# A change to a kernel

A Trainium2 kernel in raw Bass. Each change is traced through the code before it is run; then its result is given, and at the end why.

## The inputs

From the reference program:

~~~python
kernel_name = 'mk_conv_preact_d1_conv_nchw256_r4_c3fd2f'
_drawn_inputs = setup_inputs
def setup_inputs(seed: int=0):
    np.random.seed(seed)
    _w = jnp.asarray
    def _rec_inputs():
        import jax
        import jax.numpy as jnp
        _gk = jax.random.key(seed)
        x = -0.0001732 + 1 * jax.random.normal(jax.random.fold_in(_gk, 1), (8, 64, 48, 48), jnp.float32)
        return x
    x = _rec_inputs()
    def _L0_conv_setup():
        import jax, jax.numpy as jnp
        import numpy as np
        B, IN_C, OUT_C, K, S, H, W = (8, 64, 64, 3, 8, 48, 48)
        key = jax.random.key(seed)
        k1, k2, k3, k4, k5 = jax.random.split(key, 5)
        fan_in = IN_C * K * K
        return {'x': jax.random.normal(k1, (B, IN_C, H, W), jnp.float32), 'coupler_w': jax.random.normal(k2, (S, IN_C, 1, 1), jnp.float32) * 0.05, 'coupler_b': jax.random.normal(k3, (S,), jnp.float32) * 0.05, 'weight': jax.random.normal(k4, (OUT_C, IN_C, S, K, K), jnp.float32) * (1.0 / np.sqrt(fan_in)), 'bias': jax.random.normal(k5, (OUT_C,), jnp.float32) * 0.05}
    _L0_conv_all = _L0_conv_setup()
    _L0_conv_in = {k: v for k, v in _L0_conv_all.items() if k in ('coupler_w', 'coupler_b', 'weight', 'bias')}
    del _L0_conv_all
    return {'x': x, 'L0_conv_coupler_w': _L0_conv_in['coupler_w'], 'L0_conv_coupler_b': _L0_conv_in['coupler_b'], 'L0_conv_weight': _L0_conv_in['weight'], 'L0_conv_bias': _L0_conv_in['bias']}
def setup_inputs(seed=0):
    import zlib
    import numpy as np
    out = dict(_drawn_inputs(seed))
    spreads = {}
    factors = {'L0_conv_coupler_b': 3.982}
    for name, (base, spread) in spreads.items():
        noise = np.random.default_rng([zlib.crc32(name.encode()), seed]).standard_normal(out[name].shape)
        drawn = base * np.exp(spread * noise) if base else spread * noise
        out[name] = jnp.asarray(drawn.astype(out[name].dtype))
    for name, factor in factors.items():
        out[name] = (out[name] * factor).astype(out[name].dtype)
    return out
~~~

## The kernel

This version passes the check below. Parts that the changes do not touch are left out, as marked.

~~~python
from contextlib import ExitStack
from concourse import mybir
F32 = mybir.dt.float32
F16 = mybir.dt.float16
I32 = mybir.dt.int32
ALU = mybir.AluOpType
ACT = mybir.ActivationFunctionType
AX = mybir.AxisListType
P = 128
IMAGES, C, H, W = 8, 64, 48, 48
SETS, K = 8, 3
HW = H * W
ROUNDS = IMAGES // 2
PW = W // 2
PAIRS = H * PW
TPI = PAIRS // P
TILES = 2 * TPI
PADDED = (H + 2) * PW
N = SETS * C
POINTS = (1, 2, 0, 3)
NP = len(POINTS)
CHUNK = 384
CHUNKS = HW // CHUNK
LOADS = 3
EPS = 1e-5
# ... lines 26 to 32 stand in the diff
PIX = 2 * TILES
SOON = 6
SOON_PIX = 2 * SOON
LOOK = 2
SETS_OF_BANKS = 3
WARM_SMALL = 18
WARM_MORE = 3
W_STEPS = 8
# ... lines 41 to 46 stand in the diff
BIAS_FIRST_AT = (0, 0, 4, 5, 10, 13)
TAIL_PARTS = 2
# ... lines 49 to 62 stand in the diff
        def sem(name):
# ... lines 64 to 75 stand in the diff
        inverse = sb("inverse", [P, 2])
        scale = sb("scale", [P, 2])
        half_scale = sb("half_scale", [P, 2])
        minus_half_scale = sb("minus_half_scale", [P, 2])
        undo = sb("undo", [P, 2])
# ... lines 81 to 91 stand in the diff
        mean_var = sb("mean_var", [P, 2])
        x_sum = sb("x_sum", [P, 2])
# ... lines 94 to 110 left out
        v_head = sb("v_head", [P, NP, PADDED], F16)
        v_tail = sb("v_tail", [P, NP, PADDED], F16)
# ... lines 113 to 116 left out
        share = sb("share", [P, PIX])
# ... lines 118 to 126 stand in the diff
        quarter = sb("quarter", [P, 2, SETS // 4, C])
        mixed = sb("mixed", [P, 2, C])
        x_res = [sb(f"x_res{b}", [P, TPI, 2, C]) for b in range(2)]
# ... lines 130 to 133 left out
        y_out = [sb(f"y_out{b}", [P, TPI, 2, C]) for b in range(2)]
# ... lines 135 to 142 stand in the diff
        consts_loaded = sem("consts_loaded")
        w_loaded = [sem(f"w_loaded{r}") for r in range(K)]
        ready = sem("ready")
# ... lines 146 to 159 stand in the diff
        x_ahead = sem("x_ahead")
# ... lines 161 to 167 left out
        bounds_set = sem("bounds_set")
        scale_ready = sem("scale_ready")
        v_done = sem("v_done")
        v_first = [sem(f"v_first{k}") for k in range(NP)]
        v_scaled = sem("v_scaled")
        edge_done = sem("edge_done")
        h_done = sem("h_done")
        t_done = sem("t_done")
        h_first = sem("h_first")
        h_zero = sem("h_zero")
        t_first = sem("t_first")
# ... lines 179 to 185 stand in the diff
        exp_rest = sem("exp_rest")
# ... lines 187 to 189 left out
        ops_in = [[sem(f"ops_in{b}_{g}") for g in range(2)] for b in range(2)]
        m1_done = sem("m1_done")
        m2_done = sem("m2_done")
        m1_copied = sem("m1_copied")
        seeded = sem("seeded")
        y_done = sem("y_done")
        even_done = sem("even_done")
        negated = sem("negated")
# ... lines 198 to 208 left out
        stored = [sem(f"stored{b}") for b in range(2)]
# ... lines 210 to 217 left out
        def point_operands(k, rows=slice(0, H)):
# ... lines 219 to 224 left out
        def x_part(m, k):
            cols = slice(k * (HW // LOADS), (k + 1) * (HW // LOADS))
            return x_raw[:, cols], x_pair[m, :, cols]
        block = ctx.enter_context(nc.Block())
        @block.sync
        def _(sp):
            def wait(signal, value):
# ... lines 232 to 285 stand in the diff
                sp.dma_start(out_v[ROUNDS - 1, 1, :, TPI - 1, :],
                             y_out[1][:, TPI - 1, :, :].rearrange("p a c -> p (a c)")).then_inc(stored[1], 16)
            def store(b, n, t0, t1):
                wait(out_done, n * TILES + b * TPI + t1 + 1)
                sp.dma_start(out_v[n, b, :, t0:t1, :],
                             y_out[b][:, t0:t1, :, :].rearrange("p t a c -> p t (a c)")).then_inc(stored[b], 16)
            for k in range(LOADS):
                sp.dma_start(*x_part(0, k)).then_inc(x_loaded[k], 16)
# ... lines 294 to 304 stand in the diff
            def round_(n, more):
                wait(half_done, n * TILES + SETS_OF_BANKS)
                wait(out_done, n * TILES + 1)
# ... lines 308 to 328 left out
        def _(pe):
# ... lines 330 to 338 left out
            def logits(m):
                pe.wait_ge(h_done, m * NP + 2)
                pe.wait_ge(t_done, m * NP + 2)
                lg = logit_ps.rearrange("p (b t a s) -> p t a b s", b=2, t=TPI, a=2)
                for t in range(TPI):
                    at = slice(PW + t * P, PW + (t + 1) * P)
                    parts = [(v, k, c) for k in range(2) for v, c in ((v_head, 0), (v_head, 1), (v_tail, 0))]
                    for n, (v, k, c) in enumerate(parts):
# ... lines 347 to 430 stand in the diff
                    if i < TILES - 2 and not (begin and i == 0):
                        first_points(i + 2, n, begin and i + 2 == FIRST_TILES)
                    elif i >= TILES - 2 and more:
                        first_points(i + 2 - TILES, n + 1)
# ... lines 435 to 438 left out
            def warm_small(count):
                for k in range(count):
                    nc.tensor.matmul(w_bank[:, 2 * P:3 * P], ones[:, :], ones[:, :], start=True, stop=True)
            pe.wait_ge(ready, 1)
# ... lines 443 to 471 stand in the diff
            round_(ROUNDS - 1, False)
            pe.wait_ge(xb_done, ROUNDS * 2 * BIAS_PARTS)
            for k in range(0, SETS, 2):
                pe.wait_ge(last_steps[0], k + 2)
                last = nc.tensor.matmul(w_bank[:, 0:2 * C], eye_mat, last_prod[:, k:k + 2, :].rearrange("p s c -> p (s c)"),
# ... lines 477 to 482 left out
        def _(act):
# ... lines 484 to 494 left out
            def scaled_point(m, k):
                act.wait_ge(scale_ready, m + 1)
                act.wait_ge(v_done, (m - 1) * NP + k + 1)
                if k >= 2:
                    act.wait_ge(edge_done, m * 2 + k - 1)
                act.activation(v_pts[:, k, :], v_pts[:, k, :], ACT.Identity, bias=shift[:, 0:1] if k == 0 else 0.0,
                               scale=norm_scale[:, 0:1]).then_inc(v_scaled, 1)
# ... lines 502 to 512 stand in the diff
                act.activation(v_head[:, k, PW:PW + PAIRS], v_pts[:, k, :], ACT.Copy).then_inc(h_done, 1)
            def first_heads(k, part):
# ... lines 515 to 518 left out
                lo, hi = ((0, FIRST_PAIRS), (FIRST_PAIRS, PAIRS))[part]
                if part == 1:
                    act.wait_ge(h_done, k)
# ... lines 522 to 584 left out
            def copy_m1(i, n):
                act.wait_ge(m1_done, n * TILES + i + 1)
                act.wait_ge(seeded, n * 2 * TILES + 2 * i + 2)
                act.activation(m1_sb[:, i % LOOK, :], pair[i % SETS_OF_BANKS][:, 0, :], ACT.Copy) \
                    .then_inc(m1_copied, SEEDED + 1 if isinstance(n, int) and n == 0 and i == SEEDED else 1)
# ... lines 590 to 598 left out
            def round_(n, more, ahead, copied=0):
                for i in range(TILES):
# ... lines 601 to 620 left out
                    if ahead and i == LOAD_AT:
# ... lines 622 to 637 stand in the diff
                act.activation(cw_pts[:, 0, 0, :], cw_pair, ACT.Copy, scale=minus_half_scale[:, 1:2]).then_inc(c_heads, 1)
            def bound_of(r):
# ... lines 640 to 682 stand in the diff
            round_(0, True, True, 3)
# ... lines 684 to 687 left out
        def _(dve):
# ... lines 689 to 766 left out
            def seed(i, n, pixels=(0, 1)):
                plus, minus = (pair[i % SETS_OF_BANKS][:, a, :] for a in range(2))
                m1 = m1_sb[:, i % LOOK, :]
                if 0 in pixels:
                    dve.wait_ge(m2_done, n * TILES + i + 1)
                    dve.wait_ge(m1_copied, n * TILES + i + 1)
                    dve.tensor_tensor(plus, minus, m1, ALU.add).then_inc(seeded, 1)
                if 1 in pixels:
                    dve.tensor_tensor(minus, m1, minus, ALU.subtract).then_inc(seeded, 1)
# ... lines 776 to 827 left out
            def round_(n, more, begin=False):
                for i in range(TILES):
# ... lines 830 to 876 left out
                    if i + 2 < TILES:
                        seed(i + 2, n)
                    elif more:
                        seed(i + 2 - TILES, n + 1)
                if more:
# ... lines 882 to 913 stand in the diff
                dve.scalar_tensor_tensor(cw_pts[:, 1, 1:3, :], cw_two, half_scale[:, 1:2], cw_pts[:, 0, 1:3, :],
                                         ALU.mult, ALU.subtract)
                dve.scalar_tensor_tensor(cw_pts[:, 1, 0, :], cw_pair, minus_half_scale[:, 1:2], cw_pts[:, 0, 0, :],
                                         ALU.mult, ALU.subtract).then_inc(c_tails, 1)
            def first_input_point(part):
                rows = (slice(0, FIRST_ROWS), slice(FIRST_ROWS, H))[part]
# ... lines 920 to 923 left out
            def first_head(k):
                dve.wait_ge(v_first[k], (1, 2)[k])
                dve.tensor_scalar(v_head[:, k, PW:PW + FIRST_PAIRS], v_pts[:, k, 0:FIRST_PAIRS], norm_scale[:, 0:1], None,
                                  ALU.mult).then_inc(h_zero, 1)
            def input_tails_of(k, part, nth=0):
                lo, hi = ((0, FIRST_PAIRS), (FIRST_PAIRS, PAIRS))[part]
                if part == 0:
                    dve.wait_ge(h_zero if k < 2 else h_first, k + 1 if k < 2 else k - 1)
                else:
                    dve.wait_ge(h_done, nth)
                dve.scalar_tensor_tensor(v_tail[:, k, PW + lo:PW + hi], v_pts[:, k, lo:hi], norm_scale[:, 0:1],
                                         v_head[:, k, PW + lo:PW + hi], ALU.mult, ALU.subtract) \
# ... lines 936 to 942 stand in the diff
                                  ALU.bitwise_and).then_inc(w_chain, 1)
                dve.wait_ge(w_chain, 3)
                dve.reciprocal(inverse[:, :], magnitude[:, :]).then_inc(w_chain, 1)
                dve.wait_ge(w_chain, 4)
                for dst, by in ((half_scale, W_TOP / 2), (scale, W_TOP), (minus_half_scale, -W_TOP / 2)):
# ... lines 948 to 954 stand in the diff
            aggregate(0)
            dve.wait_ge(consts_loaded, 16)
            dve.tensor_reduce(w_max[:, 1:2], cw_pair, axis=AX.X, op=ALU.max,
                              apply_absolute_value=True).then_inc(w_chain, 1)
            group_variance(0)
            dve.tensor_scalar(twice_mean[:, :], group_ps[:, 0:1], 2.0, None, ALU.mult).then_inc(prep, 1)
# ... lines 961 to 963 left out
                first_head(k)
# ... lines 965 to 987 stand in the diff
            add_up(0, 0)
# ... lines 989 to 998 left out
        def _(pool):
            def inverse_deviation(m):
                pool.wait_ge(prep, m * PREP_CHAIN + 5)
                pool.tensor_tensor(rstd[:, :], var_eps[:, :], minus_half[:, :], ALU.pow).then_inc(rstd_done, 1)
# ... lines 1003 to 1013 stand in the diff
                for part in range(TAIL_PARTS):
                    lo, hi = part * (PAIRS // TAIL_PARTS), (part + 1) * (PAIRS // TAIL_PARTS)
                    last = pool.tensor_tensor(v_tail[:, k, PW + lo:PW + hi], v_pts[:, k, lo:hi],
                                              v_head[:, k, PW + lo:PW + hi], ALU.subtract)
                last.then_inc(t_done, 1)
            def input_point(m, k):
                pool.wait_ge(x_ahead, m * 16)
                pool.wait_ge(x_moments, m * 4)
                pool.wait_ge(t_done, m * NP - NP + 2 * (k // 2) + 2)
# ... lines 1023 to 1077 left out
            last.then_inc(ready, 1)
            pool.wait_ge(ready, 1)
            pool.memset(quarter[:, 0, 0, 0:1], 0.0).then_inc(half_used, LOOK)
            pool.memset(mixed[:, 0, 0:1], 0.0).then_inc(out_done, 1)
            for b in range(2):
                pool.memset(y_out[b][:, 0, 0, 0:1], 0.0).then_inc(stored[b], 16)
            for j in range(LOADS - 1):
                pool.wait_ge(x_loaded[j], 16)
# ... lines 1086 to 1102 stand in the diff
            for nth, k in enumerate((1, 0)):
                rest_head(k, nth)
            for k in range(2, NP):
                raw_point(k, LOADS - 1)
            def late_tails(k):
                pool.wait_ge(h_done, k + 1)
                pool.wait_ge(t_done, k)
                cols = slice(PW + FIRST_PAIRS, PW + PAIRS)
# ... lines 1111 to 1118 left out
            pool.wait_ge(consts_loaded, 16)
# ... lines 1120 to 1123 left out
def kernel(x, L0_conv_coupler_w, L0_conv_coupler_b, L0_conv_weight, L0_conv_bias):
    import numpy as np
    import concourse.bacc as bacc
    from concourse.bass_utils import run_bass_kernel_spmd
# ... lines 1128 to 1135 stand in the diff
    coupler = np.zeros((P, 2 * SETS), np.float32)
    for b in range(2):
# ... lines 1138 to 1149 stand in the diff
    nc = bacc.Bacc("TRN2", target_bir_lowering=False, num_devices=1)
    args = {name: nc.dram_tensor(name, a.shape, F32, kind="ExternalInput").ap() for name, a in host.items()}
    out = nc.dram_tensor("out", x_pix.shape, F32, kind="ExternalOutput").ap()
    program(nc, out=out, **args)
    got = run_bass_kernel_spmd(nc, [host], core_ids=[0]).results[0]["out"]
    return got.reshape(IMAGES, H, W, C).transpose(0, 3, 1, 2)
~~~

## The check

Each version is built for the chip and then run in the instruction-level simulator with its race detector on. The run must end, and the outputs must be finite and agree with the reference within bounds. A version can fail by a data race, a semaphore race, a deadlock, NaN or inf, wrong values, a read of memory that it has not written, or a refusal by the build. The simulator fills memory that was never written with NaN and refuses most reads of bytes that still belong to an earlier tile. The race detector takes semaphore waits and drains, with what follows from them, as order. Queue order serves between TensorE's matmuls and transposes, except in the row-tile case below; on another engine it does not order a compute instruction's write after an earlier compute instruction's read, whatever the distance. It also counts as data races, when nothing orders them, two engines on one PSUM bank and 32-partition quadrant, reads included; two matmuls from different row tiles of one tiling mode into one bank and quadrant; and two Pool instructions in which different Q7 cores both read or both write the same 16 partitions, the cores being counted from each operand's start partition. A wait on an engine's compute instruction covers its earlier compute instructions. Most reads of SBUF or PSUM bytes last written under another tensor's name are refused, padding included.

## Change 1, to the kernel above

~~~diff
--- before.py
+++ after.py
@@ -26,7 +26,6 @@
 X_SCALE = 512.0
 W_TOP = 2.0 ** 14
 TINY = 2.0 ** -100
-W_TAILS_OF_POINT = ((3, 3), (5, 5), (8, 8), (9, 9))
 FIRST_ROWS = 24
 FIRST_PAIRS = FIRST_ROWS * PW
 FIRST_TILES = 4
@@ -41,6 +40,7 @@
 SCALED_STEPS = 6
 PREP_CHAIN = 15
 F_PARTS = 4
+FIRST_PARTS = 2
 BIAS_TILES = 3
 BIAS_PARTS = TPI // BIAS_TILES
 BIAS_AT = (0, 0, 1, 2, 3, 4)
@@ -49,14 +49,14 @@
 SUMS_AT = (4, 4)
 SQUARES_AT = (5, 6)
 EVEN_TILES = 3
-SEEDED = 2
+SEEDED = 1
 NEG_COLS = (K - 1) * PW + SEEDED * P
 POINTS_AT = (5, 6, 7, 8)
 HEADS_AT = (9, 10, 12, 13)
 TAILS_TILE = (8, 9, 11, 12)
 EDGES_AT = 11
 LOAD_AT = 14
-def program(nc, x, x_pix, weight, weight_mix, constants, out):
+def program(nc, x, x_pix, weight, constants, out):
     with ExitStack() as ctx:
         def sb(name, shape, dt=F32):
             return ctx.enter_context(nc.sbuf_tensor(name, shape, dt))
@@ -64,12 +64,11 @@
             return ctx.enter_context(nc.semaphore(name))
         w_raw = sb("w_raw", [P, K, K, N])
         w_junk = sb("w_junk", [P, K, N])
-        w_mix = sb("w_mix", [P, 2, N])
-        w_mix_head = sb("w_mix_head", [P, 2, N], F16)
-        w_pt2 = sb("w_pt2", [P, K, N])
-        w_head = sb("w_head", [P, NP, K, N], F16)
-        w_tail = sb("w_tail", [P, NP, 2, N], F16)
-        w_max_part = sb("w_max_part", [P, K])
+        w_sum2 = sb("w_sum2", [P, N])
+        w_pt2 = sb("w_pt2", [P, N])
+        w_head = sb("w_head", [P, 2, K, N], F16)
+        w_tail = sb("w_tail", [P, 2, K, N], F16)
+        w_max_part = sb("w_max_part", [P, K + 1])
         w_max = sb("w_max", [P, 2])
         tiny = sb("tiny", [P, 2])
         magnitude = sb("magnitude", [P, 2])
@@ -81,11 +80,13 @@
         ones = sb("ones", [P, P])
         ones_exp = sb("ones_exp", [1, 1])
         cw_pts = sb("cw_pts", [P, 2, 3, 2 * SETS], F16)
-        consts = sb("consts", [P, 3 * P + 2 * SETS + SETS + C])
+        consts = sb("consts", [P, 3 * P + 2 * SETS + SETS + C + 1])
+        sign_mat = sb("sign_mat", [P, P])
         mean_mat, diff_mat, eye_mat = (consts[:, k * P:(k + 1) * P] for k in range(3))
         cw_pair = consts[:, 3 * P:3 * P + 2 * SETS]
         cb_all = consts[:, 3 * P + 2 * SETS:3 * P + 3 * SETS]
         bias_all = consts[:, 3 * P + 3 * SETS:3 * P + 3 * SETS + C]
+        sign = consts[:, 3 * P + 3 * SETS + C:3 * P + 3 * SETS + C + 1]
         minus_half = sb("minus_half", [P, 1])
         x_raw = sb("x_raw", [P, HW])
         stats = sb("stats", [P, CHUNKS, 6])
@@ -118,9 +119,8 @@
         mix = sb("mix", [P, PIX, SETS])
         sel_next = sb("sel_next", [P, PIX * (SETS + 1)])
         sel_now = sb("sel_now", [P, PIX * (SETS + 1)])
-        op = [sb(f"op{b}", [P, 2, NP, PADDED], F16) for b in range(2)]
+        op = [sb(f"op{b}", [P, 2, 2, PADDED], F16) for b in range(2)]
         op_neg = sb("op_neg", [P, 2, NEG_COLS], F16)
-        op_two = [sb(f"op_two{b}", [P, 2, PADDED], F16) for b in range(2)]
         m1_sb = sb("m1_sb", [P, LOOK, N])
         high = sb("high", [P, 2, SETS // 2, C])
         half = sb("half", [P, LOOK, 2, SETS // 2, C])
@@ -135,8 +135,7 @@
         pair = [ctx.enter_context(nc.psum_tensor(f"pair{s}", [P, 2, N], F32)) for s in range(SETS_OF_BANKS)]
         side = ctx.enter_context(nc.psum_tensor("side", [P, N], F32))
         w_bank = ctx.enter_context(nc.psum_tensor("w_bank", [P, N], F32))
-        w_outer = y_out[1][:, :, :, :].rearrange("p t a c -> p (t a c)")[:, 0:N]
-        w_pt1 = [pair[2][:, 0, :], pair[2][:, 1, :], w_bank[:, :]]
+        w_pts = [w_bank[:, :], pair[2][:, 1, :], w_pt2[:, :]]
         logit_ps = side[:, 0:PIX * SETS]
         group_ps = side[:, PIX * SETS:PIX * SETS + 3]
         bound_ps = side[:, PIX * SETS + 4:PIX * SETS + 6]
@@ -146,14 +145,13 @@
         w_bounds = sem("w_bounds")
         w_chain = sem("w_chain")
         w_added = sem("w_added")
-        w_point1 = sem("w_point1")
-        w_point2 = sem("w_point2")
+        w_added_up = sem("w_added_up")
         w_row2 = sem("w_row2")
-        w_heads = [sem(f"w_heads{k}") for k in range(NP)]
-        w_tails = sem("w_tails")
-        w_minus = sem("w_minus")
-        w_mix_loaded = sem("w_mix_loaded")
-        w_mix_heads = sem("w_mix_heads")
+        w_row2_outer = sem("w_row2_outer")
+        w_middle = sem("w_middle")
+        sign_made = sem("sign_made")
+        w_heads = [sem(f"w_heads{k}") for k in range(2)]
+        w_tails = [sem(f"w_tails{k}") for k in range(2)]
         c_heads = sem("c_heads")
         c_tails = sem("c_tails")
         x_loaded = [sem(f"x_loaded{k}") for k in range(LOADS)]
@@ -179,7 +177,6 @@
         late_scaled = sem("late_scaled")
         first_pt = [sem(f"first_pt{k}") for k in range(2)]
         first_late = sem("first_late")
-        rest_in = [sem(f"rest_in{g}") for g in range(2)]
         logit_done = sem("logit_done")
         exp_done = sem("exp_done")
         rest_steps = sem("rest_steps")
@@ -232,54 +229,26 @@
                 sp.wait_ge(signal, value)
                 sp.nop(nofuse=True)
             def fill_ops(b, g, m):
-                lo, pts = C * b, slice(2 * g, 2 * g + 2)
-                heads = v_head[lo:lo + C, pts, :]
-                wait(h_done, m * NP + 2 * g + 2)
-                sp.dma_start(op[b][0:C, :, pts, :], heads.unsqueeze(1).to_broadcast([C, 2, 2, PADDED])) \
-                    .then_inc(ops_in[b][g], 16)
-                sp.dma_start(op[b][C:P, 1, pts, 0:PAIRS], heads[:, :, PW:PW + PAIRS]).then_inc(ops_in[b][g], 16)
-                if g == 0:
-                    sp.dma_start(op_two[b][C:P, :, :], v_head[lo:lo + C, 1, :].unsqueeze(1).to_broadcast([C, 2, PADDED])) \
-                        .then_inc(ops_in[b][g], 16)
-                else:
-                    sp.dma_start(op_two[b][0:C, :, :], heads).then_inc(ops_in[b][g], 16)
-                wait(t_done, m * NP + 2 * g + 2)
-                sp.dma_start(op[b][C:P, 0, pts, :], v_tail[lo:lo + C, pts, :]).then_inc(ops_in[b][g], 16)
-            def first_fill_head(k):
-                cols, below = slice(0, PW + FIRST_PAIRS), slice(0, FIRST_PAIRS)
-                wait(h_zero, k + 1)
-                sp.dma_start(op[0][0:C, 0, k, cols], v_head[0:C, k, cols]).then_inc(first_pt[k], 16)
-                sp.dma_start(op[0][C:P, 1, k, below], v_head[0:C, k, PW:PW + FIRST_PAIRS]).then_inc(first_pt[k], 16)
-            def first_fill_tail(k):
-                cols = slice(0, PW + FIRST_PAIRS)
-                wait(t_first, k + 1)
-                sp.dma_start(op[0][C:P, 0, k, cols], v_tail[0:C, k, cols]).then_inc(first_pt[k], 16)
-            def first_fill_late():
-                pts, cols, below = slice(2, NP), slice(0, PW + FIRST_PAIRS), slice(0, FIRST_PAIRS)
-                heads = v_head[0:C, pts, :]
-                wait(h_first, NP - 2)
-                sp.dma_start(op[0][0:C, 0, pts, cols], heads[:, :, cols]).then_inc(first_late, 16)
-                sp.dma_start(op[0][0:C, 1, pts, cols], heads[:, :, cols]).then_inc(first_late, 16)
-                sp.dma_start(op[0][C:P, 1, pts, below], heads[:, :, PW:PW + FIRST_PAIRS]).then_inc(first_late, 16)
-                sp.dma_start(op_two[0][0:C, :, cols], heads[:, :, cols]).then_inc(first_late, 16)
-                wait(t_first, NP)
-                sp.dma_start(op[0][C:P, 0, pts, cols], v_tail[0:C, pts, cols]).then_inc(first_late, 16)
+                lo = C * b
+                for part, (done, src) in enumerate(((h_done, v_head), (t_done, v_tail))):
+                    wait(done, m * NP + 2 * g + 2)
+                    for half_of_array in range(2):
+                        at = C * half_of_array
+                        sp.dma_start(op[b][at:at + C, part, g, :], src[lo:lo + C, 2 * g + half_of_array, :]) \
+                            .then_inc(ops_in[b][g], 16)
+            def first_fill(k, part):
+                at, cols = C * (k % 2), slice(0, PW + FIRST_PAIRS)
+                src = (v_head, v_tail)[part]
+                sp.dma_start(op[0][at:at + C, part, k // 2, cols], src[0:C, k, cols]) \
+                    .then_inc(first_pt[k] if k < 2 else first_late, 16)
             def rest_fill(g):
-                pts = slice(2 * g, 2 * g + 2)
-                cols, below = slice(PW + FIRST_PAIRS, PADDED), slice(FIRST_PAIRS, PAIRS)
-                heads = v_head[0:C, pts, :]
-                wait(h_done, 2 * g + 2)
-                sp.dma_start(op[0][0:C, 0, pts, cols], heads[:, :, cols]).then_inc(ops_in[0][g], 16)
-                sp.dma_start(op[0][0:C, 1, pts, cols], heads[:, :, cols]).then_inc(rest_in[g], 16)
-                sp.dma_start(op[0][C:P, 1, pts, below], heads[:, :, PW + FIRST_PAIRS:PW + PAIRS]).then_inc(ops_in[0][g], 16)
-                if g == 0:
-                    sp.dma_start(op_two[0][C:P, :, cols],
-                                 v_head[0:C, 1, cols].unsqueeze(1).to_broadcast([C, 2, PADDED - PW - FIRST_PAIRS])) \
-                        .then_inc(ops_in[0][g], 16)
-                else:
-                    sp.dma_start(op_two[0][0:C, :, cols], heads[:, :, cols]).then_inc(ops_in[0][g], 16)
-                wait(t_done, 2 * g + 2)
-                sp.dma_start(op[0][C:P, 0, pts, cols], v_tail[0:C, pts, cols]).then_inc(ops_in[0][g], 16)
+                cols = slice(PW + FIRST_PAIRS, PADDED)
+                for part, (done, src) in enumerate(((h_done, v_head), (t_done, v_tail))):
+                    wait(done, 2 * g + 2)
+                    for half_of_array in range(2):
+                        at = C * half_of_array
+                        sp.dma_start(op[0][at:at + C, part, g, cols], src[0:C, 2 * g + half_of_array, cols]) \
+                            .then_inc(ops_in[0][g], 16)
             def load_res(b, n):
                 sp.dma_start(x_res[b].rearrange("p t a c -> p t (a c)"), x_pix_v[n, b, :, :, :]).then_inc(xres_in[b], 16)
             def last_store():
@@ -294,11 +263,18 @@
             sp.dma_start(consts[:, :], constants).then_inc(consts_loaded, 16)
             for r in range(K):
                 sp.dma_start(w_raw[:, r, :, :].rearrange("p b n -> p (b n)"), weight[:, r, :]).then_inc(w_loaded[r], 16)
-            sp.dma_start(w_mix[:, :, :].rearrange("p b n -> p (b n)"), weight_mix).then_inc(w_mix_loaded, 16)
             for k in range(2):
-                first_fill_head(k)
-                first_fill_tail(k)
-            first_fill_late()
+                wait(h_zero, k + 1)
+                first_fill(k, 0)
+            for k in range(2):
+                wait(t_first, k + 1)
+                first_fill(k, 1)
+            wait(h_first, NP - 2)
+            for k in range(2, NP):
+                first_fill(k, 0)
+            wait(t_first, NP)
+            for k in range(2, NP):
+                first_fill(k, 1)
             rest_fill(0)
             load_res(0, 0)
             rest_fill(1)
@@ -347,84 +323,73 @@
                         last = nc.tensor.matmul(lg[:, t, :, :, :], v[:, k, at], cw_pts[:, c, 1 - k:3 - k, :],
                                                 start=n == 0, stop=n == len(parts) - 1)
                 last.then_inc(logit_done, 1)
-            def point_rows(x, j, at, dst, fresh, rows=range(K)):
+            HALVES = (slice(0, C), slice(C, P))
+            TERMS = ((0, w_head), (1, w_head), (0, w_tail))
+            def shared(b, j, t, dsts, fresh, term, rows=range(K)):
+                part, w = TERMS[term]
                 for r in rows:
-                    nc.tensor.matmul(dst, x[:, 0, at + r * PW:at + r * PW + P], w_head[:, j, r, :],
-                                     start=fresh and r == 0, stop=False, skip_group_check=True)
-            def point_fifth(b, j, at, dst):
-                after = slice(at + 2 * PW, at + 2 * PW + P)
-                nc.tensor.matmul(dst, op[b][:, 0, j, after] if j == 0 else op_two[b][:, j - 2, after], w_tail[:, j, 1, :],
-                                 start=False, stop=False, skip_group_check=True)
-            def point_tails(x, j, at, dst):
-                return nc.tensor.matmul(dst, x[:, 1, at:at + P], w_tail[:, j, 0, :],
-                                        start=False, stop=True, skip_group_check=True)
-            def point(b, j, t, dst, fresh, first=False):
-                at = t * P
-                x = op[b][:, :, j, :]
-                if first:
+                    at = t * P + r * PW
+                    for lanes, dst in zip(HALVES, dsts):
+                        last = nc.tensor.matmul(dst, op[b][lanes, part, j, at:at + P], w[lanes, j, r, :],
+                                                start=fresh and term == 0 and r == 0, stop=term == 2 and r == K - 1,
+                                                skip_group_check=True)
+                        yield last
+            def whole(x, t, dst, fresh, term, rows=range(K)):
+                part, w = TERMS[term]
+                for r in rows:
+                    at = t * P + r * PW
+                    last = nc.tensor.matmul(dst, x[:, part, at:at + P], w[:, 0, r, :],
+                                            start=fresh and term == 0 and r == 0, stop=term == 2 and r == K - 1,
+                                            skip_group_check=True)
+                return last
+            def point_pair(b, j, t, dsts, fresh, begin=False):
+                if begin:
                     pe.wait_ge(w_heads[j], 1)
-                point_rows(x, j, at, dst, fresh)
-                if first:
-                    pe.wait_ge(w_tails, W_TAILS_OF_POINT[j][0])
-                    if j == 3:
-                        pe.wait_ge(w_minus, 1)
-                if j != 1:
-                    point_fifth(b, j, at, dst)
-                if first:
-                    pe.wait_ge(w_tails, W_TAILS_OF_POINT[j][1])
-                return point_tails(x, j, at, dst)
+                for term in range(len(TERMS)):
+                    if begin and term == 2:
+                        pe.wait_ge(w_tails[j], 1)
+                    *_, upper, lower = shared(b, j, t, dsts, fresh, term)
+                return upper, lower
+            def banks(i):
+                return pair[i % SETS_OF_BANKS][:, 0, :], pair[i % SETS_OF_BANKS][:, 1, :]
             def first_sums():
-                dsts = [(i, pair[i][:, a, :]) for i in range(2) for a in range(2 if i < SEEDED else 1)]
                 for r in range(K):
                     pe.wait_ge(w_heads[0], r + 1)
-                    for i, dst in dsts:
-                        point_rows(op[0][:, :, 0, :], 0, i * P, dst, True, (r,))
-                pe.wait_ge(w_tails, K)
-                for i, dst in dsts:
-                    point_fifth(0, 0, i * P, dst)
-                    last = point_tails(op[0][:, :, 0, :], 0, i * P, dst)
-                last.then_inc(m1_done, 2)
-                pe.wait_ge(w_point2, 2)
-                point(0, 0, 2, pair[2][:, 0, :], True).then_inc(m1_done, 1)
-            def second_heads():
-                pe.wait_ge(first_pt[1], 16 * (F_PARTS + 1))
-                pe.wait_ge(w_heads[1], 1)
+                    if r == K - 1:
+                        pe.wait_ge(w_tails[0], K - 1)
+                    for term in range(2):
+                        whole(op[0][:, :, 0, :], 0, banks(0)[0], True, term, (r,))
+                    for i in range(SEEDED, 3):
+                        for term in range(2):
+                            *_, last = shared(0, 0, i, banks(i), True, term, (r,))
+                pe.wait_ge(w_tails[0], K)
                 for i in range(SEEDED, 3):
-                    point_rows(op[0][:, :, 1, :], 1, i * P, pair[i][:, 1, :], True)
+                    *_, upper, lower = shared(0, 0, i, banks(i), True, 2)
+                    upper.then_inc(m1_done, SEEDED + 1 if i == SEEDED else 1)
+                    lower.then_inc(m2_done, SEEDED + 1 if i == SEEDED else 1)
+                whole(op[0][:, :, 0, :], 0, banks(0)[0], True, 2)
                 pe.wait_ge(negated, 1)
-                for i in range(SEEDED):
-                    point_rows(op[0][:, :, 1, :], 1, i * P, pair[i][:, 0, :], False)
-                    point_rows(op_neg, 1, i * P, pair[i][:, 1, :], False)
-            def second_tails():
-                pe.wait_ge(w_tails, W_TAILS_OF_POINT[1][1])
-                for i in range(SEEDED):
-                    point_tails(op[0][:, :, 1, :], 1, i * P, pair[i][:, 0, :])
-                    point_tails(op_neg, 1, i * P, pair[i][:, 1, :]).then_inc(m2_done, 1)
-                for i in range(SEEDED, 3):
-                    point_tails(op[0][:, :, 1, :], 1, i * P, pair[i][:, 1, :]).then_inc(m2_done, 1)
-            def first_point(i, a, n, first=False):
+                for term in range(len(TERMS)):
+                    whole(op_neg, 0, banks(0)[1], True, term)
+            def first_points(i, n, filled=False):
                 b, t = i // TPI, i % TPI
+                if t == 0 or filled:
+                    pe.wait_ge(ops_in[b][0], (n + 1) * 16 * F_PARTS)
                 pe.wait_ge(half_done, n * TILES + i + 1)
-                point(b, a, t, pair[i % SETS_OF_BANKS][:, a, :], True, first).then_inc((m1_done, m2_done)[a], 1)
-            def first_points(i, n, filled=False):
-                if i % TPI == 0 or filled:
-                    pe.wait_ge(ops_in[i // TPI][0], (n + 1) * 16 * F_PARTS)
-                if filled:
-                    pe.wait_ge(rest_in[0], 16)
-                for a in range(2):
-                    first_point(i, a, n)
+                upper, lower = point_pair(b, 0, t, banks(i), True)
+                upper.then_inc(m1_done, 1)
+                lower.then_inc(m2_done, 1)
             def last_points(i, n, begin=False):
-                b, t, s = i // TPI, i % TPI, i % SETS_OF_BANKS
+                b, t = i // TPI, i % TPI
                 if begin and i == 0:
-                    pe.wait_ge(first_late, 16 * (F_PARTS + 1))
+                    pe.wait_ge(first_late, 16 * F_PARTS)
                 elif t == 0 or (begin and i == FIRST_TILES):
                     pe.wait_ge(ops_in[b][1], (n + 1) * 16 * F_PARTS)
-                if begin and i == FIRST_TILES:
-                    pe.wait_ge(rest_in[1], 16)
-                for a in range(2):
-                    if not begin or i >= SEEDED:
-                        pe.wait_ge(seeded, n * 2 * TILES + 2 * i + a + 1 + 2 * LOOK)
-                    point(b, 2 + a, t, pair[s][:, a, :], False, begin and i == 0).then_inc(y_done, 1)
+                if not begin or i >= SEEDED:
+                    pe.wait_ge(seeded, n * 2 * TILES + 2 * i + 2 + 2 * LOOK)
+                upper, lower = point_pair(b, 1, t, banks(i), False, begin and i == 0)
+                upper.then_inc(y_done, 1)
+                lower.then_inc(y_done, 1)
             def round_(n, more, begin=False):
                 for i in range(TILES):
                     last_points(i, n, begin)
@@ -443,29 +408,25 @@
             warm_small(WARM_SMALL)
             pe.wait_ge(consts_loaded, 16)
             group_sums(0)
-            def kernel_point1(r, columns):
-                for kx in columns:
-                    last = nc.tensor.matmul(w_pt1[r], eye_mat[:, :], w_raw[:, r, kx, :], start=kx == 0, stop=kx == 1)
-                return last
+            def kernel_sum(r):
+                nc.tensor.matmul(w_pts[r], eye_mat, w_raw[:, r, 0, :], start=True, stop=False)
+                nc.tensor.matmul(w_pts[r], eye_mat, w_raw[:, r, 2, :], start=False, stop=False)
+                return nc.tensor.matmul(w_pts[r], sign_mat[:, :], w_raw[:, r, 1, :], start=False, stop=True)
             warm_small(WARM_MORE)
+            pe.wait_ge(sign_made, 1)
             for r in range(2):
                 pe.wait_ge(w_loaded[r], 16)
-                kernel_point1(r, (0, 2, 1)).then_inc(w_point1, 1)
+                kernel_sum(r).then_inc(w_added_up, 1)
             pe.wait_ge(bounds_set, 2)
             pe.wait_ge(w_chain, 2)
             nc.tensor.matmul(bound_ps, ones[:, :], tiny[:, :], start=True, stop=False)
             nc.tensor.matmul(bound_ps, ones[:, :], w_max[:, :], start=False, stop=True).then_inc(w_added, 1)
-            pe.wait_ge(w_loaded[2], 16)
-            nc.tensor.matmul(w_pt1[2], eye_mat[:, :], w_raw[:, 2, 1, :], start=True, stop=False)
-            pe.wait_ge(w_row2, 1)
-            nc.tensor.matmul(w_pt1[2], eye_mat[:, :], w_outer, start=False, stop=True).then_inc(w_point1, 1)
-            pe.wait_ge(first_pt[0], 16 * F_PARTS)
+            for k in range(2):
+                pe.wait_ge(first_pt[k], 16 * FIRST_PARTS)
             first_sums()
-            second_heads()
             pe.wait_ge(c_tails, 1)
-            pe.wait_ge(t_first, 2)
+            pe.wait_ge(t_done, 2)
             logits(0)
-            second_tails()
             round_(0, True, True)
             with pe.Fori(1, ROUNDS - 1) as n:
                 round_(n, True)
@@ -502,11 +463,10 @@
             def input_heads(m, k):
                 act.wait_ge(v_scaled, (m - 1) * NP + k + 1)
                 if k < 2:
-                    act.wait_ge(first_pt[0], 16 * F_PARTS)
-                    act.wait_ge(first_pt[1], 16 * (F_PARTS + 1))
+                    act.wait_ge(first_pt[0], 16 * FIRST_PARTS)
+                    act.wait_ge(first_pt[1], 16 * FIRST_PARTS)
                 else:
-                    act.wait_ge(first_late, 16 * (F_PARTS + 1))
-                act.wait_ge(rest_in[k // 2], 16)
+                    act.wait_ge(first_late, 16 * F_PARTS)
                 for b in range(2):
                     act.wait_ge(ops_in[b][k // 2], m * 16 * F_PARTS)
                 act.wait_ge(logit_done, m)
@@ -622,16 +582,14 @@
                         load_ahead(n + 2)
                     if more and i == 16:
                         exponentials(n + 1)
-            def w_heads_of(k, rows=slice(0, K)):
-                if k == 0 and rows.start < 2:
-                    act.wait_ge(w_point2, rows.stop)
-                elif k == 0:
-                    act.wait_ge(w_point1, K)
-                elif k == 1:
-                    act.wait_ge(w_point2, K)
-                src = (w_pt1[rows.start], w_pt2[:, :, :], w_raw[:, :, 0, :], w_raw[:, :, 2, :])[k]
-                dst = w_head[:, k, rows.start, :] if k == 0 else w_head[:, k, :, :]
-                act.activation(dst, src, ACT.Copy, scale=half_scale[:, 0:1] if k < 2 else scale[:, 0:1]).then_inc(w_heads[k], 1)
+            def w_heads_of(r):
+                if r < 2:
+                    act.wait_ge(w_added_up, r + 1)
+                else:
+                    act.wait_ge(w_row2, 1)
+                act.activation(w_head[:, 0, r, :], w_pts[r], ACT.Copy, scale=half_scale[:, 0:1]).then_inc(w_heads[0], 1)
+            def w_heads_of_outer():
+                act.activation(w_head[:, 1, :, :], w_raw[:, :, 0, :], ACT.Copy, scale=scale[:, 0:1]).then_inc(w_heads[1], 1)
             def coupler_heads():
                 act.activation(cw_pts[:, 0, 1:3, :], cw_pair.unsqueeze(1).to_broadcast([P, 2, 2 * SETS]), ACT.Copy,
                                scale=half_scale[:, 1:2]).then_inc(c_heads, 1)
@@ -640,43 +598,33 @@
                 act.wait_ge(w_loaded[r], 16)
                 if r:
                     act.wait_ge(w_bounds, r)
-                act.activation(w_junk[0:C, :, :], w_raw[0:C, r, :, :], ACT.Abs, accum_out=w_max_part[0:C, r:r + 1]) \
+                lanes, cols = (slice(0, C), slice(0, K)) if r < 2 else (slice(0, P), slice(0, 1))
+                act.activation(w_junk[lanes, cols, :], w_raw[lanes, r, cols, :], ACT.Abs, accum_out=w_max_part[lanes, r:r + 1]) \
                     .then_inc(w_bounds, 1)
             act.wait_ge(ready, 1)
             act.activation(ones_exp[:, :], ones[0:1, 0:1], ACT.Exp)
-            def fill_beside(k):
-                cols = slice(0, PW + FIRST_PAIRS)
-                act.wait_ge(h_zero, k + 1)
-                act.dma_start(op[0][0:C, 1, k, cols], v_head[0:C, k, cols]).then_inc(first_pt[k], 16)
-                if k == 1:
-                    act.dma_start(op_two[0][C:P, :, cols],
-                                  v_head[0:C, 1, cols].unsqueeze(1).to_broadcast([C, 2, PW + FIRST_PAIRS])).then_inc(first_pt[1], 16)
+            act.wait_ge(consts_loaded, 16)
+            act.activation(sign_mat[:, :], eye_mat, ACT.Copy, scale=sign).then_inc(sign_made, 1)
             act.wait_ge(prep, 3)
             for k in range(2, NP):
                 edge(0, k)
             bound_of(0)
             first_heads(2, 0)
-            fill_beside(0)
             bound_of(1)
-            fill_beside(1)
             bound_of(2)
             first_heads(3, 0)
             act.wait_ge(w_chain, SCALED_STEPS)
             for r in range(K):
-                w_heads_of(0, slice(r, r + 1))
+                w_heads_of(r)
             act.wait_ge(w_chain, W_STEPS)
             coupler_heads()
-            w_heads_of(1)
-            act.wait_ge(w_mix_loaded, 16)
-            act.activation(w_mix_head[:, :, :], w_mix[:, :, :], ACT.Copy, scale=scale[:, 0:1]).then_inc(w_mix_heads, 1)
-            act.wait_ge(first_pt[1], 16 * (F_PARTS + 1))
-            act.activation(op_neg[:, :, :], op[0][:, :, 1, 0:NEG_COLS], ACT.Copy, scale=-1.0).then_inc(negated, 1)
-            w_heads_of(2)
-            w_heads_of(3)
-            act.wait_ge(w_tails, 6)
-            act.activation(w_tail[C:P, 3, 1, :], w_tail[C:P, 2, 1, :], ACT.Copy, scale=-1.0).then_inc(w_minus, 1)
+            w_heads_of_outer()
+            for k in range(2):
+                act.wait_ge(first_pt[k], 16 * FIRST_PARTS)
+            act.activation(op_neg[:, :, :], op[0][:, :, 0, 0:NEG_COLS], ACT.Copy, scale=sign).then_inc(negated, 1)
             load_ahead(1)
-            copy_m1(2, 0)
+            for i in range(SEEDED, 3):
+                copy_m1(i, 0)
             first_heads(2, 1)
             exponentials(0, 0)
             first_heads(3, 1)
@@ -882,32 +830,26 @@
                     take_selection(n + 1)
             dve.memset(diff_sq[:, :], 0.0).then_inc(seeded, 2 * (LOOK + SEEDED))
             dve.memset(var_eps[:, :], 0.0).then_inc(half_done, SETS_OF_BANKS)
-            def first_point_tail(r):
-                lo, hi, slot = ((0, C, 0), (C, P, 0), (0, P, 1))[r]
+            def w_tails_of(r):
                 dve.wait_ge(w_heads[0], r + 1)
-                dve.scalar_tensor_tensor(w_tail[lo:hi, 0, slot, :], w_pt1[r][lo:hi, :], half_scale[lo:hi, 0:1],
-                                         w_head[lo:hi, 0, r, :], ALU.mult, ALU.subtract).then_inc(w_tails, 1)
-            def second_point_tails():
+                dve.scalar_tensor_tensor(w_tail[:, 0, r, :], w_pts[r], half_scale[:, 0:1], w_head[:, 0, r, :],
+                                         ALU.mult, ALU.subtract).then_inc(w_tails[0], 1)
+            def w_tails_of_outer():
                 dve.wait_ge(w_heads[1], 1)
-                dve.scalar_tensor_tensor(w_tail[0:C, 1, 0, :], w_pt2[0:C, 0, :], half_scale[0:C, 0:1], w_head[0:C, 1, 0, :],
-                                         ALU.mult, ALU.subtract).then_inc(w_tails, 1)
-                both = w_tail[:, :, :, :].rearrange("p k s n -> p (k s) n")[C:P, 2:6:3, :]
-                dve.scalar_tensor_tensor(both, w_pt2[C:P, 1:3, :], half_scale[C:P, 0:1], w_head[C:P, 1, 1:3, :],
-                                         ALU.mult, ALU.subtract).then_inc(w_tails, 2)
-            def kernel_point2(r):
-                dve.wait_ge(w_point1, r + 1)
-                if r == 2:
-                    dve.wait_ge(w_heads[0], K)
-                dve.scalar_tensor_tensor(w_pt2[:, r, :], w_raw[:, r, 1, :], -2.0, w_pt1[r], ALU.mult, ALU.add) \
-                    .then_inc(w_point2, 1)
-            def mixed_tails():
-                dve.wait_ge(w_mix_heads, 1)
-                dve.scalar_tensor_tensor(w_tail[:, 2:NP, 0, :], w_mix[:, :, :], scale[:, 0:1], w_mix_head[:, :, :],
-                                         ALU.mult, ALU.subtract).then_inc(w_tails, 1)
-            def last_row_tail(k):
-                dve.wait_ge(w_heads[k], 1)
-                dve.scalar_tensor_tensor(w_tail[0:C, k, 1, :], w_raw[0:C, 2, 2 * (k - 2), :], scale[0:C, 0:1],
-                                         w_head[0:C, k, 2, :], ALU.mult, ALU.subtract).then_inc(w_tails, 1)
+                dve.scalar_tensor_tensor(w_tail[:, 1, :, :], w_raw[:, :, 0, :], scale[:, 0:1], w_head[:, 1, :, :],
+                                         ALU.mult, ALU.subtract).then_inc(w_tails[1], 1)
+            def last_kernel_row(step):
+                if step == 0:
+                    dve.wait_ge(w_loaded[2], 16)
+                    dve.tensor_tensor(w_sum2[:, :], w_raw[:, 2, 0, :], w_raw[:, 2, 2, :], ALU.add).then_inc(w_row2_outer, 1)
+                else:
+                    dve.wait_ge(w_row2_outer, 1)
+                    dve.scalar_tensor_tensor(w_pt2[:, :], w_raw[:, 2, 1, :], sign, w_sum2[:, :], ALU.mult, ALU.add) \
+                        .then_inc(w_row2, 1)
+            def middle_bound():
+                dve.wait_ge(w_loaded[2], 16)
+                dve.tensor_reduce(w_max_part[0:C, K:K + 1], w_raw[0:C, 2, 1, :], axis=AX.X, op=ALU.add,
+                                  apply_absolute_value=True).then_inc(w_middle, 1)
             def coupler_tails():
                 cw_two = cw_pair.unsqueeze(1).to_broadcast([P, 2, 2 * SETS])
                 dve.wait_ge(c_heads, 2)
@@ -936,7 +878,8 @@
                     .then_inc((t_first, t_done)[part], 1)
             def weight_bound():
                 dve.wait_ge(w_bounds, K)
-                dve.tensor_reduce(w_max[0:C, 0:1], w_max_part[0:C, :], axis=AX.X, op=ALU.max).then_inc(w_chain, 1)
+                dve.wait_ge(w_middle, 1)
+                dve.tensor_reduce(w_max[:, 0:1], w_max_part[:, :], axis=AX.X, op=ALU.max).then_inc(w_chain, 1)
             def scales():
                 dve.wait_ge(w_added, 1)
                 dve.tensor_scalar(magnitude[:, :].bitcast(I32), bound_ps.bitcast(I32), 0x7F800000, None,
@@ -948,7 +891,7 @@
                     dve.tensor_scalar(dst[:, :], inverse[:, :], by, None, ALU.mult).then_inc(w_chain, 1)
                 dve.tensor_scalar(undo[:, :], magnitude[:, :], 1.0 / (W_TOP * X_SCALE), None, ALU.mult).then_inc(w_chain, 1)
             dve.memset(tiny[:, :], TINY).then_inc(bounds_set, 1)
-            dve.memset(w_max[C:P, 0:1], 0.0).then_inc(bounds_set, 1)
+            dve.memset(w_max_part[C:P, :], 0.0).then_inc(bounds_set, 1)
             for j in range(LOADS):
                 dve.wait_ge(x_loaded[j], 16)
                 statistics(range(j * CHUNKS // LOADS, (j + 1) * CHUNKS // LOADS))
@@ -965,23 +908,20 @@
             for k in range(2):
                 input_tails_of(k, 0)
             first_input_point(1)
-            kernel_point2(0)
+            middle_bound()
             weight_bound()
-            kernel_point2(1)
+            last_kernel_row(0)
             scales()
+            last_kernel_row(1)
             input_tails_of(2, 0)
-            first_point_tail(0)
-            first_point_tail(1)
-            first_point_tail(2)
-            kernel_point2(2)
+            for r in range(K):
+                w_tails_of(r)
             input_tails_of(3, 0)
             coupler_tails()
             input_tails_of(1, 1, 1)
             input_tails_of(0, 1, 2)
-            second_point_tails()
-            mixed_tails()
-            last_row_tail(2)
-            last_row_tail(3)
+            w_tails_of_outer()
+            seed(1, 0)
             with_bias(0, 0)
             maximum(0, 0)
             less_maximum(0, 0)
@@ -1003,11 +943,10 @@
             def input_tails(m, k):
                 pool.wait_ge(h_done, m * NP + k + 1)
                 if k < 2:
-                    pool.wait_ge(first_pt[0], 16 * F_PARTS)
-                    pool.wait_ge(first_pt[1], 16 * (F_PARTS + 1))
+                    pool.wait_ge(first_pt[0], 16 * FIRST_PARTS)
+                    pool.wait_ge(first_pt[1], 16 * FIRST_PARTS)
                 else:
-                    pool.wait_ge(first_late, 16 * (F_PARTS + 1))
-                pool.wait_ge(rest_in[k // 2], 16)
+                    pool.wait_ge(first_late, 16 * F_PARTS)
                 for b in range(2):
                     pool.wait_ge(ops_in[b][k // 2], m * 16 * F_PARTS)
                 pool.wait_ge(logit_done, m)
@@ -1086,17 +1025,12 @@
                 for k in range(1, NP):
                     raw_point(k, j)
             inverse_deviation(0)
-            def outer_columns():
-                pool.wait_ge(stored[1], 16)
-                pool.wait_ge(w_loaded[2], 16)
-                pool.tensor_tensor(w_outer, w_raw[:, 2, 0, :], w_raw[:, 2, 2, :], ALU.add).then_inc(w_row2, 1)
             def rest_head(k, nth):
                 cols = slice(FIRST_PAIRS, PAIRS)
                 pool.wait_ge(v_first[k], (2, LOADS)[k])
                 pool.wait_ge(scale_ready, 1)
                 pool.tensor_tensor(v_head[:, k, PW + FIRST_PAIRS:PW + PAIRS], v_pts[:, k, cols],
                                    norm_scale[:, 0:1].to_broadcast([P, PAIRS - FIRST_PAIRS]), ALU.mult).then_inc(h_done, 1)
-            outer_columns()
             pool.wait_ge(x_loaded[LOADS - 1], 16)
             raw_point(1, LOADS - 1)
             pool.wait_ge(w_chain, W_STEPS)
@@ -1128,8 +1062,7 @@
     x = np.asarray(x)
     x_pix = x.transpose(0, 2, 3, 1).reshape(IMAGES, TPI, P, 2 * C)
     taps = np.asarray(L0_conv_weight).transpose(1, 3, 4, 2, 0).reshape(C, K, K, N)
-    weight = np.tile(taps.reshape(C, K, K * N), (2, 1, 1))
-    weight_mix = np.concatenate([taps[:, 0, 0:K:2, :], taps[:, 1, 0:K:2, :]], axis=0).reshape(P, 2 * N)
+    weight = np.concatenate([taps, taps[:, :, ::-1]], axis=0).reshape(P, K, K * N)
     same_group = np.kron(np.eye(P // 2, dtype=np.float32), np.ones((2, 2), np.float32))
     eye = np.eye(P, dtype=np.float32)
     matrices = np.stack([0.5 * same_group, eye - 0.5 * same_group, eye], axis=1)
@@ -1138,12 +1071,12 @@
         coupler[C * b:C * b + C, SETS * b:SETS * b + SETS] = np.asarray(L0_conv_coupler_w).reshape(SETS, C).T
     constants = np.concatenate([matrices.reshape(P, 3 * P), coupler,
                                 np.broadcast_to(np.asarray(L0_conv_coupler_b), (P, SETS)),
-                                np.broadcast_to(np.asarray(L0_conv_bias), (P, C))], axis=1)
+                                np.broadcast_to(np.asarray(L0_conv_bias), (P, C)),
+                                np.repeat(np.float32([[1.0], [-1.0]]), C, axis=0)], axis=1)
     host = {
         "x": x,
         "x_pix": x_pix,
         "weight": weight,
-        "weight_mix": weight_mix,
         "constants": constants,
     }
     host = {name: np.ascontiguousarray(a) for name, a in host.items()}
~~~

### Trace

1. Hunks in order.
 - Constants: `W_TAILS_OF_POINT` goes, `FIRST_PARTS = 2` arrives, `SEEDED` drops from 2 to 1, so `NEG_COLS` = 2*24 + 128 = 176. `weight_mix` leaves the signature.
 - Buffers: `w_mix`, `w_mix_head` and `op_two` go; `w_sum2`, `w_pt2` [P, N] and `sign_mat` arrive. `w_head` and `w_tail` become [P, 2, K, N], `op` becomes [P, 2, 2, PADDED], `w_max_part` gets K+1 columns and `consts` one more column, `sign`.
 - PSUM: `w_pts = [w_bank, pair[2][:, 1, :], w_pt2]` replaces `w_pt1`.
 - Semaphores: `w_added_up`, `w_row2_outer`, `w_middle`, `sign_made` and two of `w_tails` arrive; `rest_in`, `w_point1/2`, `w_minus` and the mix semaphores go.
 - SP: `fill_ops`, `first_fill` and `rest_fill` each put one point in partitions 0-63 and one in 64-127.
 - PE: `shared`, `whole`, `point_pair`, `first_sums`, `kernel_sum`.
 - ACT: `w_heads_of(r)`, `sign_mat`, a new `op_neg`, bounds by lanes, `copy_m1` for tiles 1 and 2.
 - DVE: `w_tails_of`, `last_kernel_row`, `middle_bound`, `seed(1, 0)`.
 - Pool: `outer_columns` removed. Host: weights with the lower half reversed in kx.

2. Algebra. Lower partitions carry g2, g1, g0. `kernel_sum` adds columns 0 and 2 through `eye_mat` and column 1 through `sign_mat`, which is `eye_mat` scaled per partition by +1 or -1. Upper gives g0+g1+g2, lower g0-g1+g2, the weights of points 1 and 2. `w_raw[:, :, 0, :]` is g0 above and g2 below, the outer points. `whole` over 128 partitions gives m1+m2 for tile 0; `op_neg` with `sign` gives m1-m2. These agree with `seed`, which forms `minus + m1` and `m1 - minus`.

3. Do the bounds read unwritten bytes? DVE memsets `w_max_part[C:P, :]`. `bound_of(0)` and `(1)` write [0:C, 0] and [0:C, 1], `bound_of(2)` writes [0:P, 2], and `middle_bound` writes [0:C, 3]. Every cell of [P, 4] has a writer. The memset precedes the ACT write of [C:P, 2], because ACT passes `act.wait_ge(prep, 3)` and DVE's `prep` increments come after the memset. `weight_bound` waits for `w_bounds` 3 and `w_middle` 1. `w_max[:, 0:1]` is now written whole. This closes. The smaller bound for row 2 still dominates each element, so fp16 heads stay finite.

4. Counts of the first fill. `first_pt[k]` gets a head and a tail DMA, 32 = 16 * `FIRST_PARTS`. `first_late` gets two heads and two tails, 64 = 16 * `F_PARTS`. `ops_in[b][g]` gets four DMAs per image, 64. `op_neg` reads columns 0 to 175, inside PW + FIRST_PAIRS = 600. The columns match.

5. Counts of the seeds. The DVE memset adds 2 * (2 + 1) = 6 to `seeded`. `copy_m1(1, 0)` needs 4 and `copy_m1(2, 0)` needs 6. `m1_done` and `m2_done` get 2 at tile 1 and 1 at tile 2, in all 3. `m1_copied` gets 2, then 1. `seed(1, 0)` needs `m2_done` 2 and `m1_copied` 2, and takes `seeded` to 8; `last_points(1, 0)` needs 2 + 2 + 4 = 8. No deadlock here.

6. Row tiles. `shared` sends partitions 0-63 to `dsts[0]` and 64-127 to `dsts[1]`. One [P, 512] fp32 half of `pair` is 2 KiB per partition, one bank, so the two row tiles of a call use two banks. Points 0/1 and points 2/3 keep the same half-to-bank pairing. Both operands start at the same partition, 0 or 64. The Trainium skill's PSUM page forbids row tiles sharing a bank; within `shared` they do not.

7. Who still needs the PSUM that holds the kernel sums? `kernel_sum(0)` writes `w_bank`, and `kernel_sum(1)` writes `pair[2][:, 1, :]`. Readers: ACT `act.activation(w_head[:, 0, r, :], w_pts[r], ...)` and DVE `dve.scalar_tensor_tensor(w_tail[:, 0, r, :], w_pts[r], ...)`. For r = 1 both read `pair[2][:, 1, :]`. DVE's read comes after `w_heads[0]` 2, so ACT and DVE do not meet on it.

8. When does PE overwrite that bank? `first_sums`, r = 0: `pe.wait_ge(w_heads[0], 1)`; the `w_tails[0]` wait is under `if r == K - 1` and is skipped. Then `whole` into `banks(0)[0]`, and the `for i in range(SEEDED, 3)` loop, which is nested inside `for r`, so i = 1 and 2. For i = 2, `banks(2)` is `pair[2][:, 0, :]`, `pair[2][:, 1, :]`. Term 0, r = 0 issues for the lower lanes a matmul with `start=True` into `pair[2][:, 1, :]`.

9. Is that write ordered after the two reads? `w_heads[0]` >= 1 is reached when ACT's `w_heads_of(0)` completes, the read of `w_bank`. ACT's `w_heads_of(1)` follows and raises it to 2. DVE's `w_tails_of(1)` raises `w_tails[0]` to 2 later. PE's earlier waits are `ready`, `consts_loaded`, `prep` 2, `first_pt` 32 twice (DMAs depending on `h_zero` and `t_first`), `w_chain` 2, `bounds_set`, `w_loaded` and `sign_made`; none depends on the row-1 head or tail. The only guard is `pe.wait_ge(w_tails[0], K - 1)`, at r = 2, after rows 0 and 1 have been written to that bank.

10. Could another path order it? PE and ACT after `w_heads[0]` = 1 are two streams with no edge between the row-0 matmul and the row-1 activation. Even at r = 1, `w_heads[0]` >= 2 would cover ACT but not DVE's tail read. The removed code waited for `w_point2` 2 before its first write to `pair[2][:, 0, :]`, and wrote `pair[2][:, 1, :]` only in `second_heads`, after `w_heads[1]`. So the write and the reads are unordered on every schedule, on the same bytes and all four quadrants. The values would suffer too, since w row 1 could be read back as convolution sums.

11. Remaining places. `w_pts[2]` is SBUF: `w_row2` orders ACT, and DVE wrote it itself before `w_heads[0]` 3. `w_bank` has no printed PE write between `kernel_sum(0)` and the final round. Each DVE tail has one PSUM input, which is legal. ACT's `copy_m1` waits on `m1_done`, which needs only `w_tails[0]` 3 from DVE, and DVE reaches that without later ACT work. No build refusal shows in the operands.

12. Weighing. Counts, algebra and operands hold. The fault is PE's row-0 write of tile 2 into `pair[2][:, 1, :]`, unordered with ACT's read in `w_heads_of(1)` and DVE's in `w_tails_of(1)`. The race detector takes waits and drains, with what follows from them, as order, and none orders this pair, so a data race on that bank is forecast ahead of any comparison of values.

Verdict before the run: it fails with a data race (chance of passing: 4 in 100).

### Result

The version failed with a data race.

~~~text
PsumBankConflict: PSUM bank conflict (core 0): PE WRITE(pair2) and the earlier Activation READ(pair2) both use PSUM bank 5, partitions 0-31, and nothing orders them: the earlier instruction is Activation instruction #11 and engine PE is only synchronized with Activation instructions through #10.
Prior Instruction I-2658 : ACT Activation wait:S[w_added_up]>=2 out=[dt.float16@w_head_set+512:[[3072, 128], [1, 512]]] in=[dt.float32@pair2_set+512:[[1024, 128], [1, 512]], 0, dt.float32@half_scale_set:[[2, 128], [1, 1]], 0] func=ActivationFunctionType.Copy  update:S[w_heads0]++1
Current Instruction I-275 :  PE Matmult out=[dt.float32@pair2_set+512:[[1024, 128], [1, 512]]] in=[dt.float16@w_head_set+196608:[[3072, 64], [1, 512]], dt.float16@op0_set+307456:[[4800, 64], [1, 128]]] start_tensor_calc=True stop_tensor_calc=False tile_size=(64, 128) tile_position=(64, 0) 
~~~

## Trying a fix

Steps 8 to 10 found this: PE's `start_tensor_calc=True` write at `pair2_set+512` is tile 2's row 0, and Activation #11, waiting for `w_added_up` 2, is `w_heads_of(1)`. The repair holds tile 2 until r = 2, where `w_tails[0]` >= 2 also covers DVE's read; tile 1 keeps its row order.

~~~diff
--- before.py
+++ after.py
@@ -360,7 +360,7 @@
                     for term in range(2):
                         whole(op[0][:, :, 0, :], 0, banks(0)[0], True, term, (r,))
-                    for i in range(SEEDED, 3):
+                    for i in range(SEEDED, 3 if r == K - 1 else 2):
                         for term in range(2):
-                            *_, last = shared(0, 0, i, banks(i), True, term, (r,))
+                            *_, last = shared(0, 0, i, banks(i), True, term, range(K) if i == 2 else (r,))
                 pe.wait_ge(w_tails[0], K)
                 for i in range(SEEDED, 3):
~~~

Tile 2's first matmul now follows `w_heads[0]` 3 and `w_tails[0]` 2, so both readers of `pair[2][:, 1, :]` have finished. Rows 0 to 2 of both terms are still issued once, with one `start` per bank, and no semaphore count changes. DVE needs nothing from PE's tile 2 before `w_tails[0]` 3, so no cycle arises. The remaining risk is a second race that this early stop hid, likely in left-out lines. Chance of passing: 77 in 100.

The patched version passed the check.

The run confirms that the detector finds no race on that bank once tile 2 waits for `w_tails[0]` 2. It does not show chip behaviour, since the patched version was not run on a chip. The patch cures the fault. It gives up the overlap of tile 2's rows 0 and 1 with the later weight heads, including its upper-lane matmuls, whose bank `pair[2][:, 0, :]` held no weight sum.

## Why change 1 failed

The deciding rule is the check's: two engines on one PSUM bank and quadrant need a wait between them. The Trainium skill's PSUM page has the same hazard.

Before the change, `second_heads` first wrote convolution sums to this bank, after `w_heads[1]` and the earlier `w_tails` K.

A chip could be harmed too: overlap raises `PSUM_COLLISION`, and an early matmul overwrites weights still to be read (not run).

The trace in hindsight. Steps 7 to 9 decided it, naming the bank, both readers and the late guard; the message confirms the ACT half. The DVE half is not named there, but follows from the same code.

Step 10 is false in "wrote `pair[2][:, 1, :]` only in `second_heads`": `kernel_point1(1)` wrote it too, as `w_pt1[1]`, and so did `second_tails` and the later rounds. Likewise `w_point2` 2 did not precede the "first write to `pair[2][:, 0, :]`": `kernel_point1(0)` wrote it earlier; this second claim holds for convolution sums only.

Step 11 is false in "Each DVE tail has one PSUM input": `w_tails_of(2)` reads `w_pt2` in SBUF and `w_tails_of_outer` reads `w_raw`, so two of the four have none.

The pass of the patched version settles the counts of steps 4 and 5 for the simulator.

To carry over. When a PSUM bank serves first as scratch for prepared weights and then as an accumulator, check that the accumulator's first matmul, in the first loop trip, waits for every engine's last read of the scratch.
